# Parallel attention and top-2 mixture-of-experts block after layer normalisation

A Trainium2 kernel in raw Bass, and a series of changes to it. Each change is traced through the code, then its result is given.

For each block of 512 tokens the kernel normalises the rows, runs 16-head softmax attention, routes tokens to two of eight experts, and adds both branches to the input. A Python class `Queues` collects instructions for five engine queues; `add` counts a semaphore for each named step, and `emit` places a wait in front of each instruction for the names it needs. Float32 operands of the query, key and value projections, the scores, the router's first layer and the experts are split into a rounded part and a residual, so that products are summed from several matmuls in PSUM. Eight PSUM banks are shared by role, and the dictionary `freed` holds the last reader of each bank so that the next writer waits for it. Many SBUF buffers are views of others, such as `HS` and `WEB` in `PT`, `HH` in `QS` and `KS`, `WET` in `RB`, and `acc` in `RX`, with named waits between the users.

## The inputs

The reference program's inputs, by name, type and shape:

~~~text
L0_attn_x: float32 [16, 512, 128]
L0_attn_norm_scale: float32 [128]
L0_attn_wq: float32 [128, 16, 64]
L0_attn_wk: float32 [128, 16, 64]
L0_attn_wv: float32 [128, 16, 64]
L0_attn_w_out: float32 [16, 64, 128]
L0_attn_b_out: float32 [128]
L0_ffn_rw1: float32 [128, 512]
L0_ffn_rb1: float32 [512]
L0_ffn_rw2: float32 [512, 8]
L0_ffn_rb2: float32 [8]
L0_ffn_w1: float32 [8, 128, 512]
L0_ffn_b1: float32 [8, 512]
L0_ffn_w2: float32 [8, 512, 128]
L0_ffn_b2: float32 [8, 128]
~~~

## The kernel

This version passes the check below.

~~~python
from contextlib import ExitStack
import numpy as np
import concourse.bass as bass
from concourse import mybir
F32 = mybir.dt.float32
F32R = mybir.dt.float32r
ALU = mybir.AluOpType
ACT = mybir.ActivationFunctionType
AX = mybir.AxisListType
P = 128
D = 128
S = 512
H = 16
DH = 64
HP = H // 2
QT = S // P
E = 8
HID = 512
NC = HID // P
SLOTS = H * QT
LAG = 6
NP = 8
NX = 2
BIG = 1.0e30
FILL = [1, 3, 4, 5, 7, 8, 10, 11]
LEAD = 3
VALUES = [5, 7, 9, 11]
WEIGH = [8, 10, 13, 16, 20, 24, 28]
class Queues:
    def __init__(self):
        self.items = {"pe": [], "dve": [], "act": [], "pool": [], "sp": []}
        self.count = {}
        self.value = {}
    def add(self, engine, make, needs=(), name=None, step=1, sem=None):
        key = None
        if name is not None:
            key = sem or (engine + "_" + name[0])
            self.count[key] = self.count.get(key, 0) + step
            self.value[name] = (key, self.count[key])
        self.items[engine].append((make, [self.value[n] for n in needs if n is not None], key, step))
    def emit(self, engine, eng, sems):
        seen = {}
        for make, needs, key, step in self.items[engine]:
            for sem, value in needs:
                if seen.get(sem, 0) < value:
                    eng.wait_ge(sems[sem], value)
                    seen[sem] = value
            ins = make(eng)
            if key is not None:
                ins.then_inc(sems[key], step)
def block_kernel(nc, x, wq, wk, wv, wout, ns, bout, rw1, rb1, rw2, rb2, w1, b1, w2, b2, ident, lower, pick, out):
    NB = x.shape[0] // S
    q = Queues()
    with ExitStack() as ctx:
        def sb(name, shape, dt=F32):
            return ctx.enter_context(nc.sbuf_tensor(name, shape, dt))
        xin = sb("xin", [P, NX, QT, D])
        idn = sb("idn", [P, P])
        low = sb("low", [P, E * E])
        WQ = [sb("WQhi", [P, H * DH], F32R), sb("WQlo", [P, H * DH], F32R)]
        WK = [sb("WKhi", [P, H * DH], F32R), sb("WKlo", [P, H * DH], F32R)]
        WV = [sb("WVhi", [P, H * DH], F32R), sb("WVlo", [P, H * DH], F32R)]
        R1 = [sb("R1hi", [P, HID], F32R), sb("R1lo", [P, HID], F32R)]
        W1 = [sb("W1hi", [P, E * HID], F32R), sb("W1lo", [P, E * HID], F32R)]
        W2 = sb("W2hi", [P, E * NC * D], F32R)
        W2L = sb("W2lo", [P, 2, NC * D], F32R)
        WO = sb("WO", [P, HP, D])
        R2 = sb("R2", [P, NC, 32])
        RB2 = sb("RB2", [P, 1])
        PICK = sb("PICK", [P, E])
        RB1 = sb("RB1", [P, NC])
        B1 = sb("B1", [P, E * NC])
        NS = sb("NS", [P, 1])
        BB = sb("BB", [E, D])
        BO = sb("BO", [P, 1])
        bn = sb("bn", [P, QT, 6])
        mv = sb("mv", [P, QT, 2])
        lnt = sb("lnt", [P, 4, QT])
        sqi = sb("sqi", [P, 2 * QT])
        sqo = sb("sqo", [P, 2 * QT])
        XT = [sb("XThi", [P, S], F32R), sb("XTlo", [P, S], F32R)]
        HT = [sb("HThi", [P, S], F32R), sb("HTlo", [P, S], F32R)]
        V = sb("V", [P, QT, H * DH])
        QS = sb("QS", [P, 4, S], F32R)
        KS = sb("KS", [P, 4, 2, S], F32R)
        PR = sb("PR", [P, NP, S])
        rows = PR[:, 0:2].rearrange("p k (t d) -> p k t d", t=QT)
        C1 = PR[:, 2, 0:QT * E * E].rearrange("p (t a b) -> p t a b", t=QT, a=E)
        C2 = PR[:, 2, QT * E * E:2 * QT * E * E].rearrange("p (t a b) -> p t a b", t=QT, a=E)
        LG4 = PR[:, 3, :]
        NM = sb("NM", [P, 8])
        junk = sb("junk", [1, 4])
        RS = sb("RS", [P, 2, QT, H])
        RI = sb("RI", [P, 2, QT, 2])
        RX = sb("RX", [P, QT, P])
        RB = sb("RB", [P, S])
        PT = sb("PT", [P, 4, QT, S])
        OT = sb("OT", [P, HP, S])
        HS = PT[:, 0:2].rearrange("p a b s -> p (a b) s")
        WEB = PT[:, 2:4].rearrange("p a b s -> p (a b) s")
        HH = [(QS[:, 2, :], QS[:, 3, :]), (KS[:, 2, 0, :], KS[:, 2, 1, :]), (KS[:, 3, 0, :], KS[:, 3, 1, :])]
        LG = sb("LG", [P, QT, E])
        gt = PR[:, 3, 0:8 * QT * E].rearrange("p (k t e) -> p k t e", k=8, t=QT)
        gm = sb("gm", [P, 2, QT])
        WE = sb("WE", [P, 2, QT, E])
        WET = RB[0:E, :]
        acc = RX
        whole = acc[:].rearrange("p t d -> p (t d)")
        w2_lo = nc.dram_tensor("w2_lo", (E, P, NC * D), F32, kind="Internal").ap()
        we_rows = nc.dram_tensor("we_rows", (E, S), F32, kind="Internal").ap()
        bank = [ctx.enter_context(nc.psum_tensor(f"bank{i}", [P, 512], F32)) for i in range(8)]
        SR, TR, GB, OB, MB = [0, 1, 2], [3, 4], 5, 6, 7
        XR = TR + [OB]
        freed = {}
        turn = {"S": 0, "T": 0, "X": 0}
        def ring(name, banks):
            b = banks[turn[name] % len(banks)]
            turn[name] += 1
            return b
        add = q.add
        xv = x.rearrange("(b t p) d -> b p t d", t=QT, p=P)
        ov = out.rearrange("(b t p) d -> b p t d", t=QT, p=P)
        def load(name, dst, src):
            add("sp", lambda e: e.dma_start(dst, src), name=("load", name), step=16, sem="load_" + name)
        def load_x(b):
            add("sp", lambda e: e.dma_start(xin[:, b % NX], xv[b]),
                needs=[("st", b - NX)] if b >= NX else [],
                name=("x", b), step=16, sem=f"x_{b % NX}")
        wq_s = PT[:, 0, 0:2].rearrange("p a b -> p (a b)")
        wk_s = PT[:, 1, 0:2].rearrange("p a b -> p (a b)")
        wv_s = PT[:, 2, 0:2].rearrange("p a b -> p (a b)")
        r1_s = PT[:, 3, 0]
        def stage(n):
            src = (w1 if n < E else w2)[:, n % E * 512:(n % E + 1) * 512]
            add("sp", lambda e: e.dma_start(OT[:, 4 + n % 4, :], src), needs=[split_name(n - 4)] if n >= 4 else [],
                name=("stage", n), step=16, sem=f"stage_{n % 4}")
        def split_name(n):
            return ("wlo", "w1" if n < E else "w2", n % E)
        load_x(0)
        load("id", idn[:], ident)
        load("ns", NS[:], ns)
        load("wq", wq_s, wq)
        load("wk", wk_s, wk)
        load("wv", wv_s, wv)
        load("r1", r1_s, rw1)
        for n in range(4):
            stage(n)
        if NB > 1:
            load_x(1)
        load("low", low[:], lower)
        load("r2", R2[:].rearrange("p a b -> p (a b)"), rw2)
        load("rb2", RB2[:], rb2)
        load("rb1", RB1[:], rb1)
        load("b1", B1[:], b1)
        load("wo", WO[:].rearrange("p a b -> p (a b)"), wout)
        load("b2", BB[0:E, :], b2)
        load("bo", BO[:], bout)
        load("pick", PICK[:], pick)
        def stats(b, part=None):
            if part is None:
                for k in range(8):
                    stats(b, k)
            elif part == 0:
                for t in range(QT):
                    add("dve", lambda e, t=t: e.bn_stats(bn[:, t, :], xin[:, b % NX, t, :]),
                        needs=[("x", b), ("ln", b - 1, "mv") if b else None], name=("ln", b, "bn"))
            elif part == 1:
                for t in range(QT):
                    add("dve", lambda e, t=t: e.bn_aggr(mv[:, t, :], bn[:, t, :]),
                        needs=[("ln", b, "bn"), ("rows", b - 1) if b else None], name=("ln", b, "mv"))
            elif part == 2:
                add("dve", lambda e: e.tensor_scalar(lnt[:, 0, :], mv[:, :, 1], 1e-5, None, ALU.add),
                    needs=[("ln", b, "mv")], name=("ln", b, "a"))
            elif part == 3:
                add("dve", lambda e: e.reciprocal(sqi[:, 0:QT], lnt[:, 0, :]),
                    needs=[("ln", b, "a"), ("sqrt", b - 1) if b else None], name=("ln", b, "ra"))
            elif part == 4:
                add("dve", lambda e: e.tensor_tensor(lnt[:, 1, :], mv[:, :, 1], sqi[:, 0:QT], ALU.mult),
                    needs=[("ln", b, "ra")], name=("ln", b, "ms"))
            elif part == 5:
                add("dve", lambda e: e.tensor_scalar(lnt[:, 2, :], lnt[:, 1, :], 1e-6, None, ALU.add),
                    needs=[("ln", b, "ms")], name=("ln", b, "mse"))
            elif part == 6:
                add("dve", lambda e: e.reciprocal(lnt[:, 3, :], lnt[:, 2, :]),
                    needs=[("ln", b, "mse")], name=("ln", b, "rm"))
            else:
                add("dve", lambda e: e.tensor_tensor(sqi[:, QT:2 * QT], lnt[:, 3, :], sqi[:, 0:QT], ALU.mult),
                    needs=[("ln", b, "rm")], name=("ln", b, "rr"))
        def roots(b):
            add("act", lambda e: e.activation(sqo[:], sqi[:], ACT.Sqrt),
                needs=[("ln", b, "rr"), ("rows", b - 1) if b else None], name=("sqrt", b))
        def make_rows(b, ks=(1, 0)):
            for k in ks:
                for t in range(QT):
                    add("dve", lambda e, k=k, t=t: e.tensor_scalar(
                        rows[:, k, t, :], xin[:, b % NX, t, :], mv[:, t, 0:1], sqo[:, k * QT + t:k * QT + t + 1],
                        ALU.subtract, ALU.mult),
                        needs=[("sqrt", b), ("T", b - 1, SLOTS - 1) if b else None],
                        name=("rows", b) if k == 0 else ("hrows", b))
        def turn_rows(b, k):
            bk = GB if k else MB
            for t in range(QT):
                add("pe", lambda e, t=t: e.transpose(bank[bk][:, t * P:(t + 1) * P], rows[:, k, t, :], idn[:]),
                    needs=[("hrows" if k else "rows", b), ("load", "id"), freed.get(bk)], name=("hT" if k else "xT", b))
            T = HT if k else XT
            name = "hTs" if k else "xTs"
            old = None
            if b:
                old = ("S", b - 1, SLOTS - 1) if k else ("w1", b - 1, E * NC - 1)
            if k:
                add("dve", lambda e: e.tensor_scalar(T[0][:], bank[bk][:], NS[:], None, ALU.mult),
                    needs=[("hT", b), old, ("load", "ns")], name=(name, b, 0))
                add("dve", lambda e: e.scalar_tensor_tensor(T[1][:], bank[bk][:], NS[:], T[0][:],
                                                            ALU.mult, ALU.subtract),
                    needs=[(name, b, 0)], name=(name, b, 1))
            else:
                add("dve", lambda e: e.tensor_copy(T[0][:], bank[bk][:]), needs=[("xT", b), old], name=(name, b, 0))
                add("dve", lambda e: e.tensor_tensor(T[1][:], bank[bk][:], T[0][:], ALU.subtract),
                    needs=[(name, b, 0)], name=(name, b, 1))
            freed[bk] = (name, b, 1)
        def three(e, ps, w, m):
            e.matmul(ps, w[1], m[0], start=True, stop=False)
            e.matmul(ps, w[0], m[1], start=False, stop=False)
            return e.matmul(ps, w[0], m[0], start=False, stop=True)
        def halves(T, *idx):
            return [t[idx] for t in T]
        def preload(b, func):
            add("act", lambda e: e.activation(junk[:, 1:2], junk[:, 0:1], func), needs=[("junk",)])
        def split_weights(name, src, T, n, scale=1.0, on="pool"):
            for c in range(n) if isinstance(n, int) else n:
                s = slice(c * 512, (c + 1) * 512)
                add("act", lambda e, s=s: e.mul(T[0][:, s], src[:, s], scale), needs=[("load", name)], name=("whi", name, c))
                if on == "dve":
                    add("dve", lambda e, s=s: e.scalar_tensor_tensor(
                        T[1][:, s], src[:, s], scale, T[0][:, s], ALU.mult, ALU.subtract),
                        needs=[("whi", name, c)], name=("wlo", name, c))
                    continue
                if scale != 1.0:
                    add("pool", lambda e, s=s: e.tensor_scalar(src[:, s], src[:, s], scale, None, ALU.mult),
                        needs=[("whi", name, c)], name=("wsc", name, c))
                add("pool", lambda e, s=s: e.tensor_tensor(T[1][:, s], src[:, s], T[0][:, s], ALU.subtract),
                    needs=[("whi", name, c), ("wsc", name, c) if scale != 1.0 else None], name=("wlo", name, c))
        def split_chunk(n):
            ex = n % E
            s = slice(ex * 512, (ex + 1) * 512)
            src = OT[:, 4 + n % 4, :]
            hi = (W1[0] if n < E else W2)[:, s]
            lo = W1[1][:, s] if n < E else W2L[:, ex % 2, :]
            add("act", lambda e: e.copy(hi, src), needs=[("stage", n)], name=("whi",) + split_name(n)[1:])
            add("pool", lambda e: e.tensor_tensor(lo, src, hi, ALU.subtract),
                needs=[("whi",) + split_name(n)[1:], ("w2st", ex - 2) if n >= E + 2 else None], name=split_name(n))
            if n >= E:
                add("sp", lambda e: e.dma_start(w2_lo[ex], W2L[:, ex % 2, :].bitcast(F32)),
                    needs=[split_name(n)], name=("w2st", ex), step=16, sem=f"w2st_{ex % 2}")
            if n + 4 < 2 * E:
                stage(n + 4)
        def load_low(m):
            if m < NB * E:
                add("sp", lambda e: e.dma_start(W2L[:, m % 2, :].bitcast(F32), w2_lo[m % E]),
                    needs=[("w2st", E - 2), ("w2st", E - 1), ("w2", (m - 2) // E, (m - 2) % E) if m >= 2 else None],
                    name=("w2lo", m), step=16, sem=f"w2lo_{m % 2}")
        add("dve", lambda e: e.memset(junk[:], 0.5), name=("junk",))
        preload(0, ACT.Sqrt)
        stats(0)
        roots(0)
        make_rows(0, (1,))
        split_weights("wk", wk_s, WK, [0], on="dve")
        split_weights("wq", wq_s, WQ, [0], DH ** -0.5, on="dve")
        turn_rows(0, 1)
        def values(b, ts=range(QT)):
            for t in ts:
                for f in range(2):
                    bk = ring("S", SR)
                    add("pe", lambda e, t=t, f=f, bk=bk: three(
                        e, bank[bk][:], halves(HT, slice(None), slice(t * P, (t + 1) * P)),
                        halves(WV, slice(None), slice(f * 512, (f + 1) * 512))),
                        needs=[("hTs", b, 1), ("wlo", "wv", f), freed.get(bk)], name=("V", b, t, f))
                    eng = "act" if f else "dve"
                    copy = (lambda e, o, i: e.copy(o, i)) if f else (lambda e, o, i: e.tensor_copy(o, i))
                    add(eng, lambda e, t=t, f=f, bk=bk, copy=copy: copy(e, V[:, t, f * 512:(f + 1) * 512], bank[bk][:]),
                        needs=[("V", b, t, f), ("PV", b - 1, HP - 1) if b else None], name=("Vs", f, b, t))
                    freed[bk] = ("Vs", f, b, t)
        def project_pair(b, p, key):
            W, name = (WK, "k") if key else (WQ, "q")
            pb = GB if key or p else MB
            add("pe", lambda e: three(e, bank[pb][:], halves(W, slice(None), slice(p * P, (p + 1) * P)),
                                      halves(HT, slice(None), slice(None))),
                needs=[("hTs", b, 1), ("wlo", "w" + name, p // 4), freed.get(pb)], name=(name, b, p))
            n = b * HP + p
            old = pair_free(n)
            for j in range(2):
                hi, lo, src, own, other, h = pair_tiles(p, key, j)
                add("act", lambda e, hi=hi, src=src: e.copy(hi, src), needs=[(name, b, p), *old], name=(name + "hi", b, p, j))
        def pair_free(n):
            old = [("S", (n - 2) // HP, (n - 2) % HP * 8 + 7)] if n >= 2 else []
            if n % HP == 1 and n > HP:
                old.append(("w2", n // HP - 1, E - 1))
            return old
        def pair_tiles(p, key, j):
            h = (2 * p + j) % 4
            own, other = slice(j * DH, (j + 1) * DH), slice((1 - j) * DH, (2 - j) * DH)
            hi = KS[own, h, 0, :] if key else QS[own, h, :]
            lo = KS[own, h, 1, :] if key else QS[other, h, :]
            return hi, lo, bank[GB if key or p else MB][own, :], own, other, h
        def low_pair(b, p, key):
            name = "k" if key else "q"
            n = b * HP + p
            old = pair_free(n)
            for j in range(2):
                hi, lo, src, own, other, h = pair_tiles(p, key, j)
                add("dve", lambda e, hi=hi, lo=lo, src=src: e.tensor_tensor(lo, src, hi, ALU.subtract),
                    needs=[(name + "hi", b, p, j), *old], name=(name + "lo", b, p, j))
                if key:
                    add("sp", lambda e, h=h, own=own, other=other: e.dma_start(
                        KS[other, h].bitcast(F32), KS[own, h].bitcast(F32)),
                        needs=[(name + "lo", b, p, j), *old], name=("kdup", b, p, j), step=16, sem=f"kdup_{h}")
            freed[GB if key or p else MB] = (name + "lo", b, p, 1)
        def scores(b, i):
            h, t = divmod(i, QT)
            n = b * SLOTS + i
            p, j = divmod(h, 2)
            bk = ring("S", SR)
            def make(e):
                e.matmul(bank[bk][:], QS[:, h % 4, t * P:(t + 1) * P], KS[:, h % 4, 1, :], start=True, stop=False)
                return e.matmul(bank[bk][:], QS[:, h % 4, t * P:(t + 1) * P], KS[:, h % 4, 0, :], start=False, stop=True)
            add("pe", make, needs=[("qlo", b, p, j), ("klo", b, p, j), ("kdup", b, p, j), freed.get(bk)], name=("S", b, i))
            add("dve", lambda e: e.tensor_reduce(NM[:, n % 8:n % 8 + 1], bank[bk][:], AX.X, ALU.max, negate=True),
                needs=[("S", b, i), ("exp", (n - 8) // SLOTS, (n - 8) % SLOTS) if n >= 8 else None],
                name=("max", b, i))
            freed[bk] = ("exp", b, i)
            return bk
        def probs(b, i, bk):
            h, t = divmod(i, QT)
            n = b * SLOTS + i
            need = [("max", b, i)]
            if n >= NP:
                need.append(("T", (n - NP) // SLOTS, (n - NP) % SLOTS))
            if b >= 2:
                need.append(("ri", b - 2, h // 2))
            if b and i == 2:
                need.append(("gate", b - 1, 5))
            if b and i == 3:
                need.append(("gate", b - 1, 16))
            if i < 2:
                need.append(("xT", b))
            add("act", lambda e: e.activation(PR[:, n % NP, :], bank[bk][:], ACT.Exp, bias=NM[:, n % 8:n % 8 + 1],
                                              accum_out=RS[:, b % 2, t, h:h + 1]),
                needs=need, name=("exp", b, i))
        def turn_probs(b, i):
            h, t = divmod(i, QT)
            n = b * SLOTS + i
            bk = ring("T", TR)
            def make(e):
                for j in range(QT):
                    m = e.transpose(bank[bk][:, j * P:(j + 1) * P], PR[:, n % NP, j * P:(j + 1) * P], idn[:])
                return m
            add("pe", make, needs=[("exp", b, i), freed.get(bk)], name=("T", b, i))
            old = []
            m = b * H + h - 4
            if m >= 0:
                old = [("PV", m // H, m % H // 2)]
            if b and h < 2:
                old = [lo_name(b - 1, E * NC - 1), lo_name(b - 1, E * NC - 2), ("lg", b - 1)]
            if b and h in (2, 3):
                old = [("acc", b - 1, E - 1)]
            if b == 0 and h < 4:
                old = [("wlo",) + (("wq", 1), ("wk", 1), ("wv", 1), ("r1", 0))[h]]
            dst = PT[:, h % 4, :, t * P:(t + 1) * P]
            src = bank[bk][:].rearrange("p (j q) -> p j q", j=QT)
            if i % 2:
                add("act", lambda e: e.copy(dst, src), needs=[("T", b, i), *old], name=("PTa", b, h, t))
                freed[bk] = ("PTa", b, h, t)
            else:
                add("dve", lambda e: e.tensor_copy(dst, src), needs=[("T", b, i), *old], name=("PTd", b, h, t))
                freed[bk] = ("PTd", b, h, t)
        def pv(b, p, k):
            def make(e):
                for j in range(2):
                    h = 2 * p + j
                    m = e.matmul(bank[OB][j * DH:(j + 1) * DH, :], V[:, k, h * DH:(h + 1) * DH], PT[:, h % 4, k, :],
                                 start=(k == 0), stop=(k == QT - 1))
                return m
            needs = []
            if k == 0:
                h = 2 * p + 1
                needs = [("PTd", b, h, 2), ("PTa", b, h, 3), ("Vs", 0, b, QT - 1), ("Vs", 1, b, QT - 1), freed.get(OB)]
            add("pe", make, needs=needs, name=("PV", b, p) if k == QT - 1 else None)
        def denominators(b, p):
            n = b * HP + p
            add("dve", lambda e: e.reciprocal(RI[:, n % 2], RS[:, b % 2, :, 2 * p:2 * p + 2]),
                needs=[("exp", b, 8 * p + 7), ("rx", (n - 2) // HP, (n - 2) % HP) if n >= 2 else None],
                name=("ri", b, p))
            add("pool", lambda e: e.tensor_copy(
                RX[:].rearrange("p t (h e) -> p (t h) e", h=2),
                RI[:, n % 2].rearrange("p t h -> p (t h)").unsqueeze(2).to_broadcast([P, 2 * QT, DH])),
                needs=[("ri", b, p), ("R", (n - 1) // HP, (n - 1) % HP) if n else None,
                       ("oT", b - 1) if b and p == 0 else None], name=("rx", b, p))
        def spread(b, p):
            n = b * HP + p
            def make(e):
                for t in range(QT):
                    m = e.transpose(bank[MB][:, t * P:(t + 1) * P], RX[:, t, :], idn[:])
                return m
            prev = [("OT", (n - 1) // HP, (n - 1) % HP)] if n else []
            if b and p == 0:
                prev.append(("b2", b - 1))
                prev.append(("wrow", b - 1))
            add("pe", make, needs=[("rx", b, p), freed.get(MB)], name=("R", b, p))
            add("act", lambda e: e.copy(RB[:], bank[MB][:]), needs=[("R", b, p), *prev], name=("RB", b, p))
            freed[MB] = ("RB", b, p)
        def heads_out(b, p):
            add("dve", lambda e: e.tensor_tensor(OT[:, p, :], bank[OB][:], RB[:], ALU.mult),
                needs=[("PV", b, p), ("RB", b, p), ("OP", b - 1) if b else None,
                       split_name(8 + p) if b == 0 and p >= 4 else None], name=("OT", b, p))
            freed[OB] = ("OT", b, p)
        def attention(b):
            for i in range(SLOTS + LAG + 10):
                if i < SLOTS:
                    if i % 8 == 0 and i // 8 + 1 < HP:
                        project_pair(b, i // 8 + 1, True)
                    if i % 8 == 1 and i // 8 + 1 < HP:
                        low_pair(b, i // 8 + 1, True)
                    if i % 8 == 6 and i // 8 + 1 < HP:
                        low_pair(b, i // 8 + 1, False)
                    if i % 8 == 5 and i // 8 + 1 < HP:
                        project_pair(b, i // 8 + 1, False)
                    bk = scores(b, i)
                if b and i in FILL:
                    project(b - 1, FILL.index(i))
                if b and i == 14:
                    finish(b - 1)
                if b == 0 and i in (2, 5, 8, 11):
                    values(b, (i // 3,))
                if 0 <= i - LAG < SLOTS:
                    turn_probs(b, i - LAG)
                if i < SLOTS:
                    probs(b, i, bk)
                j = i - LAG - 9
                if j >= 0 and j % 2 == 0:
                    p, k = divmod(j // 2, 4)
                    if p < HP:
                        pv(b, p, k)
                        if k == 0:
                            denominators(b, p)
                        if k == 2:
                            spread(b, p)
                        if k == 3:
                            heads_out(b, p)
                if 26 <= i < 26 + 4 * 8 and i % 4 == 2 and b + 1 < NB:
                    stats(b + 1, (i - 26) // 4)
                if i == SLOTS and b + 1 < NB:
                    roots(b + 1)
                if i == SLOTS + 3:
                    preload(b, ACT.Silu)
                if b == 0 and i >= 2 and (i - 2) % 3 == 0 and (i - 2) // 3 < 2 * E:
                    split_chunk((i - 2) // 3)
                if b == 0 and i in (50, 51):
                    load_low(i - 50)
                if 0 <= i - SLOTS - LAG < len(tail):
                    tail[i - SLOTS - LAG](b)
        hcount = [0]
        hfree = {}
        on_pool = lambda n: n < 8 or n % 4 == 1
        def lo_name(b, n):
            return ("hloP" if on_pool(n) else "hloD", b, n)
        def hidden(b, T, off, bias, k, name, wlo):
            bk = ring("S", SR)
            add("pe", lambda e: three(e, bank[bk][:], halves(T, slice(None), slice(off, off + P)),
                                      halves(XT, slice(None), slice(None))),
                needs=[("xTs", b, 1), wlo, freed.get(bk)], name=(name, b, k))
            s = hcount[0] % 8
            hcount[0] += 1
            add("act", lambda e: e.activation(HS[:, s, :], bank[bk][:], ACT.Silu, bias=bias),
                needs=[(name, b, k), ("load", "rb1"), ("load", "b1"), hfree.get(s), ("PV", b, HP - 2)],
                name=(name + "s", b, k))
            freed[bk] = (name + "s", b, k)
            return s
        def router(b):
            return [hidden(b, R1, c * P, RB1[:, c:c + 1], c, "r1", ("wlo", "r1", 0)) for c in range(NC)]
        def expert_in(b, n):
            if n < E * NC:
                state["h", n] = hidden(b, W1, n * P, B1[:, n:n + 1], n, "w1", ("wlo", "w1", n // NC))
        def expert_halves(b, n):
            if n >= E * NC:
                return
            s = state["h", n]
            m = b * E * NC + n
            hi, lo = HH[m % 3]
            old = ("w2c", (m - 3) // (E * NC), (m - 3) % (E * NC)) if n >= 3 else ("S", b, SLOTS - 1)
            add("act", lambda e: e.copy(hi, HS[:, s, :]), needs=[("w1s", b, n), old], name=("hhi", b, n))
            add("pool" if on_pool(n) else "dve", lambda e: e.tensor_tensor(lo, HS[:, s, :], hi, ALU.subtract),
                needs=[("hhi", b, n), old], name=lo_name(b, n))
            hfree[s] = lo_name(b, n)
        def logits(b, hs):
            def make(e):
                for c in range(NC):
                    m = e.matmul(bank[MB][32 * c:32 * c + 32, :], R2[:, c, :], HS[:, hs[c], :], start=True, stop=True,
                                 tile_position=(0, 32 * c))
                return m
            add("pe", make, needs=[("r1s", b, NC - 1), ("load", "r2"), freed.get(MB)], name=("lg", b))
            for s in hs:
                hfree[s] = ("lg", b)
            add("dve", lambda e: e.tensor_scalar(LG4, bank[MB][:], RB2[:], None, ALU.add),
                needs=[("lg", b), ("load", "rb2"), ("T", b, SLOTS - 1)], name=("lgs", b))
            freed[MB] = ("lgs", b)
        def turn_logits(b):
            def make(e):
                for t in range(QT):
                    m = e.matmul(bank[MB][:, t * E:(t + 1) * E], LG4[:, t * P:(t + 1) * P], PICK[:], start=True, stop=True)
                return m
            add("pe", make, needs=[("lgs", b), ("load", "pick"), freed.get(MB)], name=("lgT", b))
        def gates(b):
            last = [("lgT", b)]
            def step(k, make, *more):
                add("dve", make, needs=[*last, *more], name=("gate", b, k))
                last[0] = ("gate", b, k)
            every = [P, QT, E, E]
            l1 = LG[:].unsqueeze(2).to_broadcast(every)
            l2 = LG[:].unsqueeze(3).to_broadcast(every)
            lw = low[:].rearrange("p (a b) -> p a b", a=E).unsqueeze(1).to_broadcast(every)
            step(0, lambda e: e.tensor_copy(LG[:], bank[MB][:, 0:QT * E].rearrange("p (t e) -> p t e", t=QT)))
            freed[MB] = ("gate", b, 0)
            step(1, lambda e: e.tensor_tensor(C1, l1, l2, ALU.is_ge), ("T", b, SLOTS - 1))
            step(2, lambda e: e.tensor_tensor(C2, l1, l2, ALU.is_gt))
            step(3, lambda e: e.tensor_tensor(C1, C1, lw, ALU.mult), ("load", "low"))
            step(4, lambda e: e.tensor_tensor(C1, C1, C2, ALU.max))
            step(5, lambda e: e.tensor_reduce(gt[:, 0], C1, AX.X, ALU.add))
            step(6, lambda e: e.tensor_scalar(gt[:, 1], gt[:, 0], 2.0, None, ALU.is_lt))
            step(7, lambda e: e.tensor_scalar(gt[:, 2], gt[:, 1], -BIG, BIG, ALU.mult, ALU.add))
            step(8, lambda e: e.tensor_tensor(gt[:, 3], gt[:, 1], LG[:], ALU.mult))
            step(9, lambda e: e.tensor_tensor(gt[:, 3], gt[:, 3], gt[:, 2], ALU.add))
            step(10, lambda e: e.tensor_reduce(gm[:, 0], LG[:], AX.X, ALU.max))
            step(11, lambda e: e.tensor_reduce(gm[:, 1], gt[:, 3], AX.X, ALU.min))
            m0 = gm[:, 0].unsqueeze(2).to_broadcast([P, QT, E])
            m1 = gm[:, 1].unsqueeze(2).to_broadcast([P, QT, E])
            step(12, lambda e: e.tensor_tensor(gt[:, 4], LG[:], m1, ALU.subtract))
            step(13, lambda e: e.tensor_tensor(gt[:, 5], LG[:], m0, ALU.subtract))
            step(14, lambda e: e.tensor_tensor(gt[:, 6], gt[:, 4], gt[:, 5], ALU.add))
        def gates_end(b):
            add("act", lambda e: e.activation(gt[:, 7], gt[:, 6], ACT.Tanh, scale=0.5),
                needs=[("gate", b, 14)], name=("tanh", b))
            add("dve", lambda e: e.tensor_scalar(gt[:, 0], gt[:, 7], 0.5, 0.5, ALU.mult, ALU.add),
                needs=[("tanh", b)], name=("gate", b, 15))
            add("dve", lambda e: e.tensor_tensor(WE[:, b % 2], gt[:, 0], gt[:, 1], ALU.mult),
                needs=[("gate", b, 15)], name=("gate", b, 16))
        def turn_gates(b):
            def make(e):
                for t in range(QT):
                    m = e.transpose(bank[MB][0:E, t * P:(t + 1) * P], WE[:, b % 2, t, :], idn[:])
                return m
            add("pe", make, needs=[("gate", b, 16), freed.get(MB)], name=("gT", b))
            add("dve", lambda e: e.tensor_copy(WET, bank[MB][0:E, :]),
                needs=[("gT", b), ("OT", b, HP - 1)], name=("gTs", b))
            freed[MB] = ("gTs", b)
            add("sp", lambda e: e.dma_start(we_rows, WET),
                needs=[("gTs", b), *[("web", b - 1, ex) for ex in range(E) if b]], name=("wrow", b), step=16, sem="wrow")
            for ex in range(E):
                add("sp", lambda e, ex=ex: e.dma_start(WEB[:, ex, :], we_rows[ex:ex + 1, :].to_broadcast([P, S])),
                    needs=[("wrow", b), ("PV", b, HP - 1)], name=("web", b, ex), step=16, sem=f"web_{ex}")
        obk = {}
        def expert_out(b, n):
            ex, c = divmod(n, NC)
            m = b * E + ex
            if c == 0:
                obk[0] = ring("X", XR)
            bk = obk[0]
            hi, lo = HH[(b * E * NC + n) % 3]
            wh, wl = W2[:, n * D:(n + 1) * D], W2L[:, m % 2, c * D:(c + 1) * D]
            def make(e):
                e.matmul(bank[bk][:], wh, hi, start=(c == 0), stop=False)
                e.matmul(bank[bk][:], wl, hi, start=False, stop=False)
                return e.matmul(bank[bk][:], wh, lo, start=False, stop=(c == NC - 1))
            add("pe", make, needs=[lo_name(b, n), ("w2lo", m), ("whi", "w2", E - 1), freed.get(bk) if c == 0 else None],
                name=("w2c", b, n))
            if c < NC - 1:
                return
            obk[ex + 1] = bk
            q.value[("w2", b, ex)] = q.value[("w2c", b, n)]
            load_low(m + 2)
        def weigh(b, ex, bk):
            dst = whole if ex == 0 else WEB[:, ex, :]
            add("dve", lambda e: e.tensor_tensor(dst, bank[bk][:], WEB[:, ex, :], ALU.mult),
                needs=[("w2", b, ex), ("web", b, ex), ("R", b, HP - 1)], name=("wy", b, ex))
            freed[bk] = ("wy", b, ex)
            if ex:
                add("pool", lambda e: e.tensor_tensor(whole, whole, WEB[:, ex, :], ALU.add),
                    needs=[("wy", b, ex), ("wy", b, 0), ("acc", b, ex - 1) if ex > 1 else None], name=("acc", b, ex))
        def gate_bias(b):
            add("pe", lambda e: e.matmul(bank[OB][:], BB[:], WET, start=True, stop=False),
                needs=[("OT", b, HP - 1), ("gTs", b), ("load", "b2"), freed.get(OB)], name=("b2", b))
        def project(b, p):
            add("pe", lambda e: e.matmul(bank[OB][:], WO[:, p, :], OT[:, p, :], start=False, stop=(p == HP - 1)),
                needs=[("OT", b, HP - 1), ("load", "wo")], name=("OP", b))
            if p == HP - 1:
                add("dve", lambda e: e.scalar_tensor_tensor(whole, bank[OB][:], BO[:], whole, ALU.add, ALU.add),
                    needs=[("OP", b), ("acc", b, E - 1), ("load", "bo")], name=("part", b))
                freed[OB] = ("part", b)
        def finish(b):
            def make(e):
                for t in range(QT):
                    m = e.transpose(bank[MB][:, t * P:(t + 1) * P], acc[:, t, :], idn[:])
                return m
            add("pe", make, needs=[("part", b), freed.get(MB)], name=("oT", b))
            rows_ = xin[:, b % NX].rearrange("p t d -> p (t d)")
            add("dve", lambda e: e.tensor_tensor(rows_, bank[MB][:], rows_, ALU.add),
                needs=[("oT", b), ("x", b)], name=("sum", b))
            freed[MB] = ("sum", b)
            add("sp", lambda e: e.dma_start(ov[b], xin[:, b % NX]), needs=[("sum", b)], name=("st", b), step=16, sem="st")
            if b + NX < NB:
                load_x(b + NX)
        state = {}
        tail = [
            lambda b: state.__setitem__("r", router(b)),
            lambda b: [f(b, n) for n in range(LEAD) for f in (expert_in, expert_halves)],
            lambda b: make_rows(b + 1, (1,)) if b + 1 < NB else None,
            lambda b: logits(b, state["r"]),
        ]
        def feed_forward(b):
            more = b + 1 < NB
            for n in range(E * NC):
                ex, c = divmod(n, NC)
                expert_in(b, n + LEAD)
                if n == 0:
                    turn_logits(b)
                    gates(b)
                if n == E * NC - NC:
                    preload(b, ACT.Exp)
                    if more:
                        turn_rows(b + 1, 0)
                if n == 3:
                    gates_end(b)
                if n == 5:
                    turn_gates(b)
                expert_out(b, n)
                expert_halves(b, n + LEAD)
                if n in WEIGH:
                    ex = WEIGH.index(n)
                    weigh(b, ex, obk[ex + 1])
                if n == 5 and more:
                    make_rows(b + 1, (0,))
                if n == 3 and more:
                    turn_rows(b + 1, 1)
                if n in VALUES and more:
                    values(b + 1, (VALUES.index(n),))
                if n == 24 and more:
                    project_pair(b + 1, 0, True)
                    low_pair(b + 1, 0, True)
                if n == 26 and more:
                    project_pair(b + 1, 0, False)
                    low_pair(b + 1, 0, False)
            weigh(b, E - 1, obk[E])
            gate_bias(b)
        project_pair(0, 0, True)
        low_pair(0, 0, True)
        project_pair(0, 0, False)
        low_pair(0, 0, False)
        preload(0, ACT.Exp)
        make_rows(0, (0,))
        split_weights("wv", wv_s, WV, 2)
        split_weights("wk", wk_s, WK, [1])
        split_weights("wq", wq_s, WQ, [1], DH ** -0.5)
        split_weights("r1", r1_s, R1, 1)
        turn_rows(0, 0)
        for b in range(NB):
            attention(b)
            feed_forward(b)
        for p in range(HP):
            project(NB - 1, p)
        finish(NB - 1)
        sems = {k: ctx.enter_context(nc.semaphore("s_" + k)) for k in q.count}
        block = ctx.enter_context(nc.Block())
        @block.sync
        def _(eng):
            q.emit("sp", eng, sems)
            for k, v in q.count.items():
                if k in ("st", "wrow") or k.startswith("w2st"):
                    eng.wait_ge(sems[k], v)
        @block.tensor
        def _(eng):
            q.emit("pe", eng, sems)
        @block.vector
        def _(eng):
            q.emit("dve", eng, sems)
        @block.scalar
        def _(eng):
            q.emit("act", eng, sems)
        @block.gpsimd
        def _(eng):
            q.emit("pool", eng, sems)
def arrange(a):
    f = np.ascontiguousarray
    x = a["L0_attn_x"]
    return {
        "x": f(x.reshape(-1, D)),
        "wq": f(a["L0_attn_wq"].reshape(D, H * DH)),
        "wk": f(a["L0_attn_wk"].reshape(D, H * DH)),
        "wv": f(a["L0_attn_wv"].reshape(D, H * DH)),
        "wout": f(a["L0_attn_w_out"].reshape(HP, P, D).transpose(1, 0, 2).reshape(P, HP * D)),
        "ns": f(a["L0_attn_norm_scale"].reshape(D, 1)),
        "bout": f(a["L0_attn_b_out"].reshape(D, 1)),
        "rw1": f(a["L0_ffn_rw1"]),
        "rb1": f(a["L0_ffn_rb1"].reshape(NC, P).T),
        "rw2": f(np.pad(a["L0_ffn_rw2"].reshape(NC, P, E).transpose(1, 0, 2), ((0, 0), (0, 0), (0, 32 - E))).reshape(P, NC * 32)),
        "rb2": f(np.pad(a["L0_ffn_rb2"].reshape(E, 1), ((0, P - E), (0, 0)))),
        "w1": f(a["L0_ffn_w1"].transpose(1, 0, 2).reshape(D, E * HID)),
        "b1": f(a["L0_ffn_b1"].reshape(E * NC, P).T),
        "w2": f(a["L0_ffn_w2"].reshape(E, NC, P, D).transpose(2, 0, 1, 3).reshape(P, E * NC * D)),
        "b2": f(a["L0_ffn_b2"]),
        "ident": np.eye(P, dtype=np.float32),
        "lower": np.tile(np.tril(np.ones((E, E), np.float32), -1).reshape(1, E * E), (P, 1)),
        "pick": np.tile(np.eye(32, E, dtype=np.float32), (4, 1)),
    }
def kernel(**inputs):
    import concourse.bacc as _bacc
    from concourse.bass_utils import run_bass_kernel_spmd as _run
    shape = inputs["L0_attn_x"].shape
    arrays = arrange({k: np.asarray(v) for k, v in inputs.items()})
    nc = _bacc.Bacc("TRN2", target_bir_lowering=False, num_devices=1)
    args = [nc.dram_tensor(f"in_{n}", v.shape, F32, kind="ExternalInput").ap() for n, v in arrays.items()]
    args.append(nc.dram_tensor("out_0", (shape[0] * shape[1], D), F32, kind="ExternalOutput").ap())
    block_kernel(nc, *args)
    r = _run(nc, [{f"in_{n}": v for n, v in arrays.items()}], core_ids=[0])
    return np.asarray(r.results[0]["out_0"]).reshape(shape)
~~~

## The check

Each version is built for the chip and then run in the instruction-level simulator with its race detector on. The run must end, and the outputs must be finite and agree with the reference within bounds. A version can fail by a data race (a PSUM bank conflict among them), a semaphore race, a deadlock, NaN or inf, wrong values, a read of memory that it has not written, or a refusal by the build. The simulator fills memory that was never written with NaN and refuses most reads of bytes that still belong to an earlier tile.

## Change 1, to the kernel above

~~~diff
--- before.py
+++ after.py
@@ -460,7 +460,7 @@
                     tail[i - SLOTS - LAG](b)
         hcount = [0]
         hfree = {}
-        on_pool = lambda n: n < 8 or n % 4 == 1
+        on_pool = lambda n: n < 4 or n % 4 == 1
         def lo_name(b, n):
             return ("hloP" if on_pool(n) else "hloD", b, n)
         def hidden(b, T, off, bias, k, name, wlo):
~~~

The residual subtractions in `expert_halves` for `n` = 4, 6 and 7 move from the Pool queue to the Vector queue, with `lo_name` following the new `on_pool`. Two things are to be checked: whether the Vector queue, now holding these subtractions among the steps of `gates` and `gates_end`, has no circular wait, and whether every reuse of `HS` and `HH` still waits for the engine that last uses them.

`add` looks up each wait as `self.value[n]` while the queues are being filled, so a wait can only name a step queued earlier in Python order. The Vector queue receives `gate` steps 0 to 14 at `n == 0`, the residual for 4 in loop step 1, `gates_end` in step 3, then the residuals for 6 and 7 in steps 3 and 4. The residual for 4 waits for its `hhi`, which waits for `("w2c", b, 1)`, which needs the residual for 1, on Pool since `tail`. Every chain runs backwards in queueing order, so no circle can close.

The `HS` slot of `n` is next written by `hidden` for `n + 8`, which waits for `hfree.get(s)`. That entry is `lo_name(b, n)`, now an `hloD` count for 4, 6 and 7, and that residual itself waited for `hhi`, so both readers have finished. `HH[m % 3]` is rewritten for `n + 3` after `("w2c", b, n)`, and that matmul waited for `lo_name(b, n)`. `hloP` and `hloD` have separate semaphores, each raised by one queue.

Verdict: it passes the check.

Result: the version passed the check.

## Change 2, to the kernel above

~~~diff
--- before.py
+++ after.py
@@ -90,9 +90,9 @@
         LG4 = PR[:, 3, :]
         NM = sb("NM", [P, 8])
         junk = sb("junk", [1, 4])
-        RS = sb("RS", [P, 2, QT, H])
-        RI = sb("RI", [P, 2, QT, 2])
-        RX = sb("RX", [P, QT, P])
+        RS = sb("RS", [P, 2, H, QT])
+        RI = sb("RI", [P, 2, 2, QT])
+        RT = sb("RT", [2 * QT, P])
         RB = sb("RB", [P, S])
         PT = sb("PT", [P, 4, QT, S])
         OT = sb("OT", [P, HP, S])
@@ -104,9 +104,10 @@
         gm = sb("gm", [P, 2, QT])
         WE = sb("WE", [P, 2, QT, E])
         WET = RB[0:E, :]
-        acc = RX
+        acc = sb("acc", [P, QT, D])
         whole = acc[:].rearrange("p t d -> p (t d)")
         w2_lo = nc.dram_tensor("w2_lo", (E, P, NC * D), F32, kind="Internal").ap()
+        l_rows = nc.dram_tensor("l_rows", (2 * QT, P), F32, kind="Internal").ap()
         we_rows = nc.dram_tensor("we_rows", (E, S), F32, kind="Internal").ap()
         bank = [ctx.enter_context(nc.psum_tensor(f"bank{i}", [P, 512], F32)) for i in range(8)]
         SR, TR, GB, OB, MB = [0, 1, 2], [3, 4], 5, 6, 7
@@ -344,7 +345,7 @@
             if i < 2:
                 need.append(("xT", b))
             add("act", lambda e: e.activation(PR[:, n % NP, :], bank[bk][:], ACT.Exp, bias=NM[:, n % 8:n % 8 + 1],
-                                              accum_out=RS[:, b % 2, t, h:h + 1]),
+                                              accum_out=RS[:, b % 2, h, t:t + 1]),
                 needs=need, name=("exp", b, i))
         def turn_probs(b, i):
             h, t = divmod(i, QT)
@@ -387,27 +388,26 @@
             add("pe", make, needs=needs, name=("PV", b, p) if k == QT - 1 else None)
         def denominators(b, p):
             n = b * HP + p
-            add("dve", lambda e: e.reciprocal(RI[:, n % 2], RS[:, b % 2, :, 2 * p:2 * p + 2]),
-                needs=[("exp", b, 8 * p + 7), ("rx", (n - 2) // HP, (n - 2) % HP) if n >= 2 else None],
+            add("dve", lambda e: e.reciprocal(RI[:, n % 2], RS[:, b % 2, 2 * p:2 * p + 2, :]),
+                needs=[("exp", b, 8 * p + 7), ("R", (n - 2) // HP, (n - 2) % HP) if n >= 2 else None],
                 name=("ri", b, p))
-            add("pool", lambda e: e.tensor_copy(
-                RX[:].rearrange("p t (h e) -> p (t h) e", h=2),
-                RI[:, n % 2].rearrange("p t h -> p (t h)").unsqueeze(2).to_broadcast([P, 2 * QT, DH])),
-                needs=[("ri", b, p), ("R", (n - 1) // HP, (n - 1) % HP) if n else None,
-                       ("oT", b - 1) if b and p == 0 else None], name=("rx", b, p))
+            add("pe", lambda e: e.transpose(bank[MB][0:2 * QT, 0:P], RI[:, n % 2].rearrange("p h t -> p (h t)"), idn[:]),
+                needs=[("ri", b, p), freed.get(MB)], name=("R", b, p))
         def spread(b, p):
             n = b * HP + p
-            def make(e):
-                for t in range(QT):
-                    m = e.transpose(bank[MB][:, t * P:(t + 1) * P], RX[:, t, :], idn[:])
-                return m
+            add("dve", lambda e: e.tensor_copy(RT[:], bank[MB][0:2 * QT, 0:P]),
+                needs=[("R", b, p), ("rrow", (n - 1) // HP, (n - 1) % HP) if n else None], name=("rt", b, p))
+            freed[MB] = ("rt", b, p)
+            add("sp", lambda e: e.dma_start(l_rows, RT[:]),
+                needs=[("rt", b, p), ("RB", (n - 1) // HP, (n - 1) % HP) if n else None],
+                name=("rrow", b, p), step=16, sem="rrow")
             prev = [("OT", (n - 1) // HP, (n - 1) % HP)] if n else []
             if b and p == 0:
                 prev.append(("b2", b - 1))
                 prev.append(("wrow", b - 1))
-            add("pe", make, needs=[("rx", b, p), freed.get(MB)], name=("R", b, p))
-            add("act", lambda e: e.copy(RB[:], bank[MB][:]), needs=[("R", b, p), *prev], name=("RB", b, p))
-            freed[MB] = ("RB", b, p)
+            add("sp", lambda e: e.dma_start(RB[:], l_rows.rearrange("(h t) q -> h (t q)", h=2).unsqueeze(1)
+                                            .to_broadcast([2, DH, S])),
+                needs=[("rrow", b, p), *prev], name=("RB", b, p), step=16, sem="RB")
         def heads_out(b, p):
             add("dve", lambda e: e.tensor_tensor(OT[:, p, :], bank[OB][:], RB[:], ALU.mult),
                 needs=[("PV", b, p), ("RB", b, p), ("OP", b - 1) if b else None,
@@ -441,11 +441,11 @@
                     if p < HP:
                         pv(b, p, k)
                         if k == 0:
-                            denominators(b, p)
-                        if k == 2:
                             spread(b, p)
                         if k == 3:
                             heads_out(b, p)
+                if j >= -2 and j % 8 == 6 and (j + 2) // 8 < HP:
+                    denominators(b, (j + 2) // 8)
                 if 26 <= i < 26 + 4 * 8 and i % 4 == 2 and b + 1 < NB:
                     stats(b + 1, (i - 26) // 4)
                 if i == SLOTS and b + 1 < NB:
@@ -580,7 +580,7 @@
         def weigh(b, ex, bk):
             dst = whole if ex == 0 else WEB[:, ex, :]
             add("dve", lambda e: e.tensor_tensor(dst, bank[bk][:], WEB[:, ex, :], ALU.mult),
-                needs=[("w2", b, ex), ("web", b, ex), ("R", b, HP - 1)], name=("wy", b, ex))
+                needs=[("w2", b, ex), ("web", b, ex), ("oT", b - 1) if b and ex == 0 else None], name=("wy", b, ex))
             freed[bk] = ("wy", b, ex)
             if ex:
                 add("pool", lambda e: e.tensor_tensor(whole, whole, WEB[:, ex, :], ALU.add),
@@ -673,7 +673,7 @@
         def _(eng):
             q.emit("sp", eng, sems)
             for k, v in q.count.items():
-                if k in ("st", "wrow") or k.startswith("w2st"):
+                if k in ("st", "wrow", "rrow") or k.startswith("w2st"):
                     eng.wait_ge(sems[k], v)
         @block.tensor
         def _(eng):
~~~

Softmax reciprocals are now transposed compactly into `bank[MB]` by an earlier `denominators`, copied to `RT`, and broadcast into `RB` through `l_rows`, while `acc` gets its own buffer. Two things are to be checked: whether `RB` receives each head's reciprocals in order, with every rewrite of `l_rows` after its last read, and whether `bank[MB]` stays untouched between the transpose in `denominators` and the copy in `spread`.

`spread` sends `RT` to `l_rows` after `("rt", b, p)` and after the previous pair's `RB` transfer, so a rewrite of `l_rows` follows its last read. The broadcast into `RB` waits for `("rrow", b, p)` and the previous pair's `OT`, and `heads_out` waits for `("RB", b, p)`. The pairs pass through in order.

With `j = i - LAG - 9` and `LAG` 6, `denominators(b, 0)` is queued at slot 13 and `spread(b, 0)` at slot 15. At slot 14 of each block after the first stands `finish(b - 1)`, whose four transposes of `acc` fill all of `bank[MB]`. `denominators` records nothing in `freed[MB]`, so `finish` waits for `part` and the older reader `("xTs", b, 1)`.

The Trainium skill's page "PSUM — Partial Sum Buffer" states that matmuls complete in program order, so `acc` lands over the reciprocals. On the Vector queue the wait for `oT`, placed before the `sum` step, precedes the copy to `RT`. `RT` receives rows of transposed `acc`, and heads 0 and 1 of those blocks are scaled by them.

Verdict: it gives wrong values.

Result: the version gave wrong values.

~~~text
output 0 (16, 512, 128): relative error 1.865e+01 (under 2e-2 is asked for); farthest at (11, 343, 24): 447.87969970703125 for -1.5884331464767456
~~~

## Change 3, to the kernel above

~~~diff
--- before.py
+++ after.py
@@ -90,9 +90,9 @@
         LG4 = PR[:, 3, :]
         NM = sb("NM", [P, 8])
         junk = sb("junk", [1, 4])
-        RS = sb("RS", [P, 2, QT, H])
-        RI = sb("RI", [P, 2, QT, 2])
-        RX = sb("RX", [P, QT, P])
+        RS = sb("RS", [P, 2, H, QT])
+        RI = sb("RI", [P, 2, 2, QT])
+        RT = sb("RT", [2 * QT, P])
         RB = sb("RB", [P, S])
         PT = sb("PT", [P, 4, QT, S])
         OT = sb("OT", [P, HP, S])
@@ -104,9 +104,10 @@
         gm = sb("gm", [P, 2, QT])
         WE = sb("WE", [P, 2, QT, E])
         WET = RB[0:E, :]
-        acc = RX
+        acc = sb("acc", [P, QT, D])
         whole = acc[:].rearrange("p t d -> p (t d)")
         w2_lo = nc.dram_tensor("w2_lo", (E, P, NC * D), F32, kind="Internal").ap()
+        l_rows = nc.dram_tensor("l_rows", (2 * QT, P), F32, kind="Internal").ap()
         we_rows = nc.dram_tensor("we_rows", (E, S), F32, kind="Internal").ap()
         bank = [ctx.enter_context(nc.psum_tensor(f"bank{i}", [P, 512], F32)) for i in range(8)]
         SR, TR, GB, OB, MB = [0, 1, 2], [3, 4], 5, 6, 7
@@ -344,7 +345,7 @@
             if i < 2:
                 need.append(("xT", b))
             add("act", lambda e: e.activation(PR[:, n % NP, :], bank[bk][:], ACT.Exp, bias=NM[:, n % 8:n % 8 + 1],
-                                              accum_out=RS[:, b % 2, t, h:h + 1]),
+                                              accum_out=RS[:, b % 2, h, t:t + 1]),
                 needs=need, name=("exp", b, i))
         def turn_probs(b, i):
             h, t = divmod(i, QT)
@@ -387,27 +388,26 @@
             add("pe", make, needs=needs, name=("PV", b, p) if k == QT - 1 else None)
         def denominators(b, p):
             n = b * HP + p
-            add("dve", lambda e: e.reciprocal(RI[:, n % 2], RS[:, b % 2, :, 2 * p:2 * p + 2]),
-                needs=[("exp", b, 8 * p + 7), ("rx", (n - 2) // HP, (n - 2) % HP) if n >= 2 else None],
+            add("dve", lambda e: e.reciprocal(RI[:, n % 2], RS[:, b % 2, 2 * p:2 * p + 2, :]),
+                needs=[("exp", b, 8 * p + 7), ("R", (n - 2) // HP, (n - 2) % HP) if n >= 2 else None],
                 name=("ri", b, p))
-            add("pool", lambda e: e.tensor_copy(
-                RX[:].rearrange("p t (h e) -> p (t h) e", h=2),
-                RI[:, n % 2].rearrange("p t h -> p (t h)").unsqueeze(2).to_broadcast([P, 2 * QT, DH])),
-                needs=[("ri", b, p), ("R", (n - 1) // HP, (n - 1) % HP) if n else None,
-                       ("oT", b - 1) if b and p == 0 else None], name=("rx", b, p))
+            add("pe", lambda e: e.transpose(bank[MB][0:2 * QT, 0:P], RI[:, n % 2].rearrange("p h t -> p (h t)"), idn[:]),
+                needs=[("ri", b, p), freed.get(MB)], name=("R", b, p))
         def spread(b, p):
             n = b * HP + p
-            def make(e):
-                for t in range(QT):
-                    m = e.transpose(bank[MB][:, t * P:(t + 1) * P], RX[:, t, :], idn[:])
-                return m
+            add("dve", lambda e: e.tensor_copy(RT[:], bank[MB][0:2 * QT, 0:P]),
+                needs=[("R", b, p), ("rrow", (n - 1) // HP, (n - 1) % HP) if n else None], name=("rt", b, p))
+            freed[MB] = ("rt", b, p)
+            add("sp", lambda e: e.dma_start(l_rows, RT[:]),
+                needs=[("rt", b, p), ("RB", (n - 1) // HP, (n - 1) % HP) if n else None],
+                name=("rrow", b, p), step=16, sem="rrow")
             prev = [("OT", (n - 1) // HP, (n - 1) % HP)] if n else []
             if b and p == 0:
                 prev.append(("b2", b - 1))
                 prev.append(("wrow", b - 1))
-            add("pe", make, needs=[("rx", b, p), freed.get(MB)], name=("R", b, p))
-            add("act", lambda e: e.copy(RB[:], bank[MB][:]), needs=[("R", b, p), *prev], name=("RB", b, p))
-            freed[MB] = ("RB", b, p)
+            add("sp", lambda e: e.dma_start(RB[:], l_rows.rearrange("(h t) q -> h (t q)", h=2).unsqueeze(1)
+                                            .to_broadcast([2, DH, S])),
+                needs=[("rrow", b, p), *prev], name=("RB", b, p), step=16, sem="RB")
         def heads_out(b, p):
             add("dve", lambda e: e.tensor_tensor(OT[:, p, :], bank[OB][:], RB[:], ALU.mult),
                 needs=[("PV", b, p), ("RB", b, p), ("OP", b - 1) if b else None,
@@ -427,7 +427,7 @@
                     bk = scores(b, i)
                 if b and i in FILL:
                     project(b - 1, FILL.index(i))
-                if b and i == 14:
+                if b and i == 13:
                     finish(b - 1)
                 if b == 0 and i in (2, 5, 8, 11):
                     values(b, (i // 3,))
@@ -441,11 +441,11 @@
                     if p < HP:
                         pv(b, p, k)
                         if k == 0:
-                            denominators(b, p)
-                        if k == 2:
                             spread(b, p)
                         if k == 3:
                             heads_out(b, p)
+                if j >= -2 and j % 8 == 6 and (j + 2) // 8 < HP:
+                    denominators(b, (j + 2) // 8)
                 if 26 <= i < 26 + 4 * 8 and i % 4 == 2 and b + 1 < NB:
                     stats(b + 1, (i - 26) // 4)
                 if i == SLOTS and b + 1 < NB:
@@ -580,7 +580,7 @@
         def weigh(b, ex, bk):
             dst = whole if ex == 0 else WEB[:, ex, :]
             add("dve", lambda e: e.tensor_tensor(dst, bank[bk][:], WEB[:, ex, :], ALU.mult),
-                needs=[("w2", b, ex), ("web", b, ex), ("R", b, HP - 1)], name=("wy", b, ex))
+                needs=[("w2", b, ex), ("web", b, ex), ("oT", b - 1) if b and ex == 0 else None], name=("wy", b, ex))
             freed[bk] = ("wy", b, ex)
             if ex:
                 add("pool", lambda e: e.tensor_tensor(whole, whole, WEB[:, ex, :], ALU.add),
@@ -673,7 +673,7 @@
         def _(eng):
             q.emit("sp", eng, sems)
             for k, v in q.count.items():
-                if k in ("st", "wrow") or k.startswith("w2st"):
+                if k in ("st", "wrow", "rrow") or k.startswith("w2st"):
                     eng.wait_ge(sems[k], v)
         @block.tensor
         def _(eng):
~~~

Reciprocals now reach `RB` by a compact transpose in `bank[MB]`, `RT` and `l_rows`; `acc` gets its own buffer, and `finish` is queued at slot 13. Two things are to be checked: whether no other user of `bank[MB]`, `finish` and `logits` included, falls between `denominators` and its `spread`, and whether the waits on `rrow`, `RB` and `OT` order every reuse of `RT`, `l_rows` and `RB`.

`denominators(b, p)` is queued at `j = 8p - 2`, slot 8p + 13, and `spread(b, p)` at slot 8p + 15. In each block after the first, `finish(b - 1)` stands earlier in the body of slot 13, so the transpose of pair 0 finds `freed[MB]` equal to `("sum", b - 1)` and waits for it; in the first block it waits for `("xTs", 0, 1)`. Later pairs wait for the previous pair's `rt`. `project_pair` inside `attention` handles pairs 1 to 7, which use `bank[GB]`. The last pair occupies slots 69 to 71, and `logits`, as `tail[3]`, comes at slot 64 + 6 + 3 = 73 and waits for `("rt", b, 7)`. No user falls inside any window.

The copy to `RT` waits for the previous `rrow`, whose transfer read `RT`. Each `rrow` waits for the previous `RB`, the last read of `l_rows`. Each `RB` transfer waits for its `rrow` and the previous `OT`; pair 0 adds `b2` and `wrow` of the previous block, because `WET` lies in `RB`. Each of the two semaphores has one transfer in flight, so its count means that all data landed.

Verdict: it passes the check.

Result: the version passed the check.

## Change 4, on top of change 3

~~~diff
--- before.py
+++ after.py
@@ -391,6 +391,8 @@
             add("dve", lambda e: e.reciprocal(RI[:, n % 2], RS[:, b % 2, 2 * p:2 * p + 2, :]),
                 needs=[("exp", b, 8 * p + 7), ("R", (n - 2) // HP, (n - 2) % HP) if n >= 2 else None],
                 name=("ri", b, p))
+        def turn_denominators(b, p):
+            n = b * HP + p
             add("pe", lambda e: e.transpose(bank[MB][0:2 * QT, 0:P], RI[:, n % 2].rearrange("p h t -> p (h t)"), idn[:]),
                 needs=[("ri", b, p), freed.get(MB)], name=("R", b, p))
         def spread(b, p):
@@ -444,8 +446,10 @@
                             spread(b, p)
                         if k == 3:
                             heads_out(b, p)
+                if j >= -4 and j % 8 == 4 and (j + 4) // 8 < HP:
+                    denominators(b, (j + 4) // 8)
                 if j >= -2 and j % 8 == 6 and (j + 2) // 8 < HP:
-                    denominators(b, (j + 2) // 8)
+                    turn_denominators(b, (j + 2) // 8)
                 if 26 <= i < 26 + 4 * 8 and i % 4 == 2 and b + 1 < NB:
                     stats(b + 1, (i - 26) // 4)
                 if i == SLOTS and b + 1 < NB:
~~~

The reciprocal stays in `denominators`, queued two slots earlier, and its transpose into `bank[MB]` becomes `turn_denominators` at the old slot. Two things are to be checked: whether the earlier reciprocal still follows the `exp` that completes `RS` and the transpose that last read its half of `RI`, and whether `turn_denominators` waits for the last reader of `bank[MB]` and keeps that bank until `spread`.

Heads 2p and 2p + 1 fill their part of `RS` in slots 8p to 8p + 7. The reciprocal is now queued at `j = 8p - 4`, slot 8p + 11, and still waits for `("exp", b, 8 * p + 7)`, the last of those eight. It writes `RI[:, n % 2]` and waits for `R` of pair `n - 2`, the transpose that last read that half; that one was queued at slot 8p - 3, or at slot 61 or 69 of the preceding block for pairs 0 and 1. Both waits name steps that are already queued, so the early place is ordered.

`turn_denominators` stands at slot 8p + 13 and waits for `("ri", b, p)`, so it reads a finished half. Its `freed.get(MB)` is `("rt", b, p - 1)` for later pairs. For pair 0 it is `("sum", b - 1)`, since `finish(b - 1)` comes earlier in slot 13, or `("xTs", 0, 1)` in the first block. The copy in `spread` follows at slot 8p + 15 and waits for `("R", b, p)`. Attention's `project_pair` calls use `bank[GB]`, and `logits` comes at slot 73, after the last `spread` at 71, so the bank is kept.

Verdict: it passes the check.

Result: the version passed the check.

## Change 5, on top of change 3

~~~diff
--- before.py
+++ after.py
@@ -427,7 +427,7 @@
                     bk = scores(b, i)
                 if b and i in FILL:
                     project(b - 1, FILL.index(i))
-                if b and i == 13:
+                if b and i == 14:
                     finish(b - 1)
                 if b == 0 and i in (2, 5, 8, 11):
                     values(b, (i // 3,))
@@ -441,11 +441,11 @@
                     if p < HP:
                         pv(b, p, k)
                         if k == 0:
+                            denominators(b, p)
+                        if k == 2:
                             spread(b, p)
                         if k == 3:
                             heads_out(b, p)
-                if j >= -2 and j % 8 == 6 and (j + 2) // 8 < HP:
-                    denominators(b, (j + 2) // 8)
                 if 26 <= i < 26 + 4 * 8 and i % 4 == 2 and b + 1 < NB:
                     stats(b + 1, (i - 26) // 4)
                 if i == SLOTS and b + 1 < NB:
~~~

`denominators` moves to step `k == 0` of each head pair and `spread` to `k == 2`, while `finish` returns to slot 14. Two things are to be checked: whether `RB` is filled by the `l_rows` broadcast before `heads_out` reads it, and whether for every pair, the last included, nothing writes `bank[MB]` between the transpose in `denominators` and the copy to `RT` in `spread`.

`spread` is queued at `j = 8p + 4`, slot 8p + 19, and `heads_out` at slot 8p + 21. The multiply into `OT` waits for `("RB", b, p)`, that transfer waits for `rrow`, and `rrow` waits for `rt`. So `RB` is filled from the current `RT` before it is read.

`denominators` is queued at slot 8p + 15. `finish(b - 1)` at slot 14 precedes pair 0, and nothing else writes `bank[MB]` inside the windows of pairs 0 to 6. Pair 7 spans slots 71 to 75. `logits` is `tail[3]`, queued at slot 64 + 6 + 3 = 73, and its four matmuls with `start=True` write all 128 partitions and 512 columns of `bank[MB]`. `denominators` leaves `freed[MB]` at `("rt", b, 6)`, so that wait does not protect pair 7.

The Tensor queue holds `R` for pair 7, then `lg`. The Vector queue waits for `lg` before the `lgs` step, which stands ahead of pair 7's copy. `RT` therefore receives eight rows of partial logits, and heads 14 and 15 of every block are scaled by them.

Verdict: it gives wrong values.

Result: the version gave wrong values.

~~~text
output 0 (16, 512, 128): relative error 8.770e-02 (under 2e-2 is asked for); farthest at (11, 417, 30): -0.5407653450965881 for 0.462892085313797
~~~

## Change 6, to the kernel above

~~~diff
--- before.py
+++ after.py
@@ -104,9 +104,10 @@
         gm = sb("gm", [P, 2, QT])
         WE = sb("WE", [P, 2, QT, E])
         WET = RB[0:E, :]
-        acc = RX
+        acc = sb("acc", [P, QT, D])
         whole = acc[:].rearrange("p t d -> p (t d)")
         w2_lo = nc.dram_tensor("w2_lo", (E, P, NC * D), F32, kind="Internal").ap()
+        l_rows = nc.dram_tensor("l_rows", (2 * QT, P), F32, kind="Internal").ap()
         we_rows = nc.dram_tensor("we_rows", (E, S), F32, kind="Internal").ap()
         bank = [ctx.enter_context(nc.psum_tensor(f"bank{i}", [P, 512], F32)) for i in range(8)]
         SR, TR, GB, OB, MB = [0, 1, 2], [3, 4], 5, 6, 7
~~~

`acc` becomes an SBUF buffer of its own instead of an alias of `RX`, and a DRAM tensor `l_rows` is declared that nothing uses yet. Two things are to be checked: whether the waits written for the shared buffer still order `weigh`, `project` and `finish` on the separate `acc`, and whether all SBUF buffers, with `RX` and `acc` both allocated, fit in a partition's usable space.

`weigh` overwrites `whole` for expert 0 after `("R", b, HP - 1)`. That transpose follows `rx` of pair 7, which leads back pair by pair to `rx` of pair 0, and that one waits for `("oT", b - 1)`, the last read of `acc` in `finish`. The Pool additions wait for `wy` and the previous `acc` step, `part` waits for `("acc", b, E - 1)`, and `oT` waits for `part`. The order holds on a separate buffer.

Space is counted per partition. The two `W1` halves and `PT` take 32,768 bytes each as pair and buffer; `W2`, `V`, `KS`, `PR` and `OT` take 16,384 each; the `WQ`, `WK` and `WV` pairs and `QS` 8,192 each; `xin`, `W2L`, `WO` and the `R1`, `XT` and `HT` pairs 4,096 each; `RX` and `RB` 2,048 each. With 3,276 bytes of small buffers this makes 212,172.

The Trainium skill's page "SBUF — State Buffer" gives 224 KiB less 16 KiB of descriptor scratch, 212,992 bytes. At most 820 remain, and `acc`, allocated last, needs 4 · 128 · 4 = 2,048. `l_rows` lies in DRAM. The allocation of `acc` cannot be met.

Verdict: the build refuses it.

Result: the version was refused by the build.

~~~text
AssertionError: ran out of SBUF while allocating tensor acc (dt.float32[128, 4, 128]); need 2048B, have 544B (base=228800, top=229344)
  line 722, in kernel: block_kernel(nc, *args)
  line 107, in block_kernel: acc = sb("acc", [P, QT, D])
  line 56, in sb: return ctx.enter_context(nc.sbuf_tensor(name, shape, dt))
~~~
